# A change to a kernel

A Trainium2 kernel in raw Bass. Each change is traced through the code before it is run; then its result is given, and at the end why.

## The inputs

The reference program's inputs, by name, type and shape:

~~~text
x: float32 [64, 64, 128]
ctx_1024: float32 [64, 64, 128]
g_xattn: float32 [1]
g_ffn: float32 [1]
L0_xattn_ln1_g: float32 [128]
L0_xattn_ln1_b: float32 [128]
L0_xattn_ln2_g: float32 [128]
L0_xattn_ln2_b: float32 [128]
L0_xattn_Wq: float32 [128, 128]
L0_xattn_Wk: float32 [128, 128]
L0_xattn_Wv: float32 [128, 128]
L0_xattn_Wfc: float32 [128, 128]
L0_ffn_Wg: float32 [128, 8]
L0_ffn_Ws1: float32 [128, 256]
L0_ffn_Ws3: float32 [128, 256]
L0_ffn_Ws2: float32 [256, 128]
L0_ffn_We1: float32 [8, 128, 256]
L0_ffn_We3: float32 [8, 128, 256]
L0_ffn_We2: float32 [8, 256, 128]
~~~

## The kernel

This version passes the check below. Parts that the changes do not touch are left out, as marked.

~~~python
from contextlib import ExitStack
import concourse.bass as bass
from concourse import mybir
ALU = mybir.AluOpType
ACT = mybir.ActivationFunctionType
AX_X = mybir.AxisListType.X
F32 = mybir.dt.float32
F32R = mybir.dt.float32r
I32 = mybir.dt.int32
P = 128
EPS = 1e-5
def gated_attention_and_experts(nc, x, ctx_in, g_xattn, g_ffn, ln1_g, ln1_b, ln2_g, ln2_b,
                                wq, wk, wv, wfc, wg, ws1, ws3, ws2, we1, we3, we2, out, w_dram):
    B, L, D = x.shape
    E, _, F = we1.shape
    HEADS = 16
    HD = D // HEADS
    SCALE = float(HD) ** -0.5
    NT = B * L // P
    HG = HEADS // 4
    CG = HG * HD
    NE = E + 1
    FH = F // P
    CH = 4
    NC = NT // CH
    CT = CH * P
    UP = 2 * F
    EW = UP + FH * D
    WALL = NE * EW
    WSL = 2 * P
    SPLITS = WALL // WSL
    WS_FROM = NT - 1 - SPLITS
    T = B * L
    ROWS = CT
    SLOTS = (2 * T + E * (ROWS - 1)) // ROWS
    JMAX = T // ROWS
    DYN = SLOTS - E
    XROWS = (E - 1) * T + (DYN + 1) * ROWS
    XW = D + 2
    NOWHERE = 1000.0
    ZROWS = 8
    YROWS = 2 * T + SLOTS * ROWS
    XALL = -(-XROWS // (P * ZROWS)) * P * ZROWS
    WBUF = 3
    RING = 6
    XBUF = 4
    SHARED = NC
    BEFORE = 6
    LB = 4
    MVS = 4 * LB
    UNITS = SHARED + SLOTS
    GROUPS = [(0, 8), (8, 16), (16, 24), (24, 28), (28, 32)]
    NG = len(GROUPS)
    QW = 4 * HD
    QT = D // QW
    NHP = HEADS // 2
# ... lines 57 to 60 left out
    xs = nc.dram_tensor("expert_rows", (XALL, XW), F32).ap()
    ys = nc.dram_tensor("token_sums", (YROWS, D), F32).ap()
    with ExitStack() as stack:
        def sb(name, shape, dt=F32):
            return stack.enter_context(nc.sbuf_tensor(name, shape, dt))
        def sem(name):
            return stack.enter_context(nc.semaphore(name))
# ... lines 68 to 78 left out
        wg_raw = sb("wg_raw", [P, E])
# ... lines 80 to 111 left out
        xT_f32 = sb("xT_f32", [P, 2, D])
# ... lines 113 to 117 left out
        GT = max(z - a for a, z in GROUPS)
# ... lines 119 to 129 left out
        earlier = sb("earlier", [P, E, E])
# ... lines 131 to 157 left out
        def by_tile(v):
            return v.rearrange("p (t e) -> p t e", e=E)
        ps = stack.enter_context(nc.psum_tensor("ps", [P, 8, 512], F32))
# ... lines 161 to 174 left out
        p_logit = ps[:, 7, 2 * D:2 * D + NT * E].rearrange("p (t e) -> p t e", e=E)
# ... lines 176 to 198 left out
        k_out = sem("k_out")
# ... lines 200 to 213 left out
        fc_ready = sem("fc_ready")
# ... lines 215 to 222 left out
        w_split = sem("w_split")
        logits_ready = sem("logits_ready")
        gate_exp = sem("gate_exp")
        route = sem("route")
# ... lines 227 to 237 left out
        ranked = sem("ranked")
        pos_ready = sem("pos_ready")
        totals_ready = sem("totals_ready")
        slots_ready = sem("slots_ready")
# ... lines 242 to 259 left out
        FIRST, LAST = -3, NT + 5
        def attention_steps(step, first, unit):
            for t in range(FIRST, LAST + 1):
                step(t, t % 2)
                if t == NT:
                    first()
                if NT < t < LAST:
                    unit(t - NT - 1)
        EARLY = LAST - NT - 1
        def expert_units(unit):
            for n in range(EARLY, UNITS):
                unit(n)
        def within(i):
            return not isinstance(i, int) or 0 <= i < NT
        def reused(i, n=2):
            return not isinstance(i, int) or i >= n
        def up_bank(f, which):
            return 2 * (1 - f) + which
        def slot_of(n):
            return n - BEFORE if BEFORE <= n < BEFORE + SLOTS else None
        def chunk_of(n):
            return n if n < BEFORE else n - SLOTS
        def w_of(n, low):
            s = slot_of(n)
            if s is not None and s >= E:
                return (wbuf_lo if low else wbuf_hi)[:, (s - E) % WBUF, :]
            e = E if s is None else s
            return (w_lo if low else w_hi)[:, e * EW:(e + 1) * EW]
        def w_up(n, low, which, f):
            at = which * F + f * P
            return w_of(n, low)[:, at:at + P]
        def w_down(n, low, f):
            at = UP + f * D
            return w_of(n, low)[:, at:at + D]
        def x_chunk(n):
            return chunk_of(n) if slot_of(n) is None else slot_of(n) % 2
        def xT_tile(t, i):
            flat = t[:, :, :].rearrange("p c t -> p (c t)")
            return flat[:, i * P:(i + 1) * P] if isinstance(i, int) else flat[:, bass.ts(i, P)]
        def splits(t):
            return not isinstance(t, int) or WS_FROM <= t < WS_FROM + SPLITS
        def w_slice(t):
            t = t - WS_FROM
            return slice(t * WSL, (t + 1) * WSL) if isinstance(t, int) else bass.ts(t, WSL)
        GATE_STEP = [14, 22, 30, 34, None]
        COUNT_STEP = [16, 24, 32, 36, None]
        RANK_STEP = [17, 25, 33, 37, None]
        TAIL_UNIT = 4
        TURN_FROM = 1
        def turned_in(n):
            if n == BEFORE - 1:
                return [BEFORE, BEFORE + 1]
            return [n + 2] if n >= BEFORE and slot_of(n + 2) is not None else []
        def scatter_tiles(t):
            if 18 <= t < NT:
                return range(t - 18, t - 17)
            return {NT: [14], NT + 1: [15], NT + 2: [16, 17], NT + 3: [18, 19], NT + 4: [20, 21],
                    NT + 5: [22, 23]}.get(t, [])
        def x2_bank(t):
            return p_x2 if t <= NT else p_x2_turn if t == NT + 1 else p_x2_late
        IN_FROM = [0, 4, 8, 20]
        def stats_tiles(t):
            if t < 2:
                return {-2: [4, 5], -1: [6, 7], 0: [8, 9], 1: [10, 11]}.get(t, [])
            return [t + 10] if t + 10 < NT else []
        @block.sync
        def _(sp):
            for k, (i0, i1) in enumerate(zip(IN_FROM, IN_FROM[1:] + [NT])):
                sp.dma_start(c_sb[:, i0:i1, 0:D], ct[:, i0:i1, :]).then_inc(c_in[k], 16)
                sp.dma_start(x_sb[:, i0:i1, :], xt[:, i0:i1, :]).then_inc(x_in[k], 16)
                if k == 0:
                    sp.wait_ge(small_in, 16 * 7)
                    sp.wait_ge(w_in, 64)
            blocks = xs.rearrange("(n p r) d -> n p (r d)", p=P, r=ZROWS)
            def load_slice(j):
                if j >= RING:
                    sp.wait_ge(w_split, j - RING + 1)
                e, part = divmod(j, 3)
                if part < 2:
                    src = ((we1, we3)[part][e] if e < E else (ws1, ws3)[part])
                    to = w_raw[:, j % RING, :]
                else:
                    src = (we2[e] if e < E else ws2).rearrange("(h f) d -> f h d", f=P)
                    to = w_raw[:, j % RING, :].rearrange("p (h d) -> p h d", h=FH)
                sp.dma_start(to, src).then_inc(w_slice_in[j % RING], 16)
            def clear_rows(n):
                sp.dma_start(blocks[n], zeros[:, :]).then_inc(rows_zero, 16)
# ... lines 347 to 354 left out
            def load_rows(s):
                at = s * T if s < E else sp.value_load(slot_row[0:1, s - E:s - E + 1], min_val=0, max_val=XROWS - ROWS)
                if s >= XBUF:
                    sp.wait_ge(rows_lo, s - XBUF + 1)
                rows = xs[at:at + ROWS, :] if s < E else xs[bass.ds(at, ROWS), :]
                sp.dma_start(xrows[:, s % XBUF, :, :].rearrange("p k d -> p (k d)"),
                             rows.rearrange("(p r) d -> p (r d)", p=P)).then_inc(xrows_in[s % XBUF], 16)
            def load_weights(s):
                b = (s - E) % WBUF
                e = sp.value_load(slot_w[0:1, s - E:s - E + 1], min_val=0, max_val=(E - 1) * EW)
                if s - E >= WBUF:
                    sp.wait_ge(y_ready, BEFORE + s - WBUF + 1)
                for to, of in ((wbuf_hi, w_hi), (wbuf_lo, w_lo)):
                    sp.dma_start(to[:, b, :].bitcast(F32), of[:, bass.ds(e, EW)].bitcast(F32)).then_inc(wbuf_in[b], 16)
# ... lines 369 to 394 left out
        def _(pool):
# ... lines 396 to 411 left out
            pool.iota(order[:, :], [[-1, E]], base=E, channel_multiplier=0,
                      allow_small_or_imprecise_dtypes=True).then_inc(consts_ready, 1)
            pool.memset(minus_half[:, :, :], -0.5)
            pool.memset(eps[:, :, :], EPS).then_inc(scale_step, 1)
            pool.wait_ge(scale_step, 1)
            def tables():
# ... lines 418 to 420 left out
                pool.iota(c_sb[:, :, D].rearrange("p (c k) -> p c k", k=CH), [[CT, NC], [1, CH]], base=0,
                          channel_multiplier=CH, allow_small_or_imprecise_dtypes=True).then_inc(table_step, 1)
                pool.wait_ge(table_step, 1)
                pool.tensor_scalar(c_sb[:, :, D], c_sb[:, :, D], 1.0 / T, None, ALU.mult)
# ... lines 425 to 431 left out
                pool.iota(carry[:, 0, :], [[T // P, E]], base=0, channel_multiplier=0,
                          allow_small_or_imprecise_dtypes=True).then_inc(table_step, 1)
                pool.wait_ge(table_step, 2)
                pool.affine_select(out=not_before[:, :], in_=not_before[:, :], compare_op=ALU.is_ge, fill=0.0, base=0,
# ... lines 436 to 438 left out
                for n, t in begins.items():
                    pool.memset(t[:, :].rearrange("p (e t) -> p e t", e=E)[:, :, 0:1], 0.0)
                exact = dict(channel_multiplier=0, allow_small_or_imprecise_dtypes=True)
                pool.iota(steps512[:, :, :], [[T, E], [ROWS, JMAX - 1]], base=ROWS, **exact)
                pool.iota(slot_id[:, :], [[1, DYN]], base=0, **exact)
                pool.iota(slot_less[:, :], [[1, DYN]], base=1 - JMAX, **exact).then_inc(tables_ready, 1)
            def scatter(i):
                pool.wait_ge(pos_ready, 1 + [i < z for _, z in GROUPS].index(True))
                if i == 0:
                    pool.wait_ge(rows_zero, 16 * (XALL // (P * ZROWS)))
                for k in range(2):
                    pool.indirect_dma_start(out=xs, out_offset=bass.IndirectOffsetOnAxis(pos[:, k, i:i + 1], 0),
                                            in_=c_sb[:, i, :], in_offset=None).then_inc(scattered, 16)
            def scale_first(k, part):
                o = slice(k * LB % MVS, k * LB % MVS + LB)
                one = scale_in[:, o, 1]
                at = k * SC + 1
                if part == 0:
                    pool.wait_ge(aggr_done, (k + 1) * LB)
                    if k > 0:
# ... lines 459 to 461 left out
                    pool.tensor_tensor(one, var_eps[:, :, 1], minus_half[:, :, 1], ALU.pow).then_inc(scale_step, 1)
                if part == 1:
                    pool.wait_ge(scale_step, at + 2)
                    pool.tensor_tensor(var_x[:, :], mv[:, o, 1, 1], one, ALU.mult).then_inc(scale_step, 1)
# ... lines 466 to 468 left out
                    pool.tensor_tensor(var_x[:, :], var_x[:, :], eps[:, :, 0], ALU.add).then_inc(scale_step, 1)
                if part == 2:
                    pool.wait_ge(scale_step, at + 5)
                    pool.tensor_tensor(rstd_b[:, :], var_x[:, :], minus_half[:, :, 0], ALU.pow).then_inc(scale_step, 1)
                    pool.wait_ge(scale_step, at + 6)
                    pool.tensor_tensor(one, rstd_b[:, :], one, ALU.mult).then_inc(scale_step, 1)
                if part == 3:
                    pool.wait_ge(scale_step, at + 7)
                    pool.tensor_tensor(scale_in[:, o, 0], var_eps[:, :, 0], minus_half[:, :, 0],
                                       ALU.pow).then_inc(scale_ready, 1)
            SC = 7
            def step(t, b):
                m = 1 - b
                i = t + 1
                if within(i):
                    pool.wait_ge(k_out, i + 1)
                    if reused(i):
                        pool.wait_ge(s_ready, i - 1)
                    shape = [P, 2, HG, L]
                    pool.tensor_tensor(k_mask[:, m, :, :, :],
                                       k_st[:, m, :, :].unsqueeze(2).broadcast_to(shape),
                                       head_mask[:, :].unsqueeze(1).unsqueeze(3).broadcast_to(shape),
                                       ALU.mult).then_inc(k_masked, 1)
                i = t - 4
                if within(i):
                    pool.wait_ge(var2_done, i + 1)
                    pool.tensor_tensor(rstd2[:, b:b + 1], var2_eps[:, b:b + 1], minus_half[:, 0, 0:1],
                                       ALU.pow).then_inc(scale2_ready, 1)
                i = t - 5
                if within(i):
                    pool.wait_ge(xT_f32_ready, i + 1)
                    pool.tensor_tensor(xT_tile(xT_lo, i), xT_f32[:, m, :], xT_tile(xT_hi, i).bitcast(F32),
                                       ALU.subtract).then_inc(xT_lo_ready, 1)
                if splits(t):
                    pool.wait_ge(w_hi_ready, t - WS_FROM + 1)
                    s = w_slice(t)
                    pool.tensor_tensor(w_lo[:, s], w_raw[:, (t - WS_FROM) % RING, :], w_hi[:, s].bitcast(F32),
                                       ALU.subtract).then_inc(w_split, 1)
                if t == 0:
                    for part in range(4):
                        scale_first(1, part)
                if t >= 2 and (t + 6) // LB < NT // LB:
                    scale_first((t + 6) // LB, (t + 6) % LB)
                if t == 0:
                    tables()
                for i in scatter_tiles(t):
                    scatter(i)
            def scatter_sums(n):
                s = slot_of(n)
                pool.wait_ge(y_taken, n + 1)
                for k in range(CH):
                    pool.indirect_dma_start(out=ys, out_offset=bass.IndirectOffsetOnAxis(y_at[:, s, k:k + 1], 0),
                                            in_=yrows[:, s % 2, k * D:(k + 1) * D], in_offset=None).then_inc(
                                                ys_stored[s % 2], 16)
            def unit(n):
                if n == TAIL_UNIT:
                    for i in range(24, 28):
                        scatter(i)
                if n == TAIL_UNIT + 1:
                    for i in range(28, 32):
                        scatter(i)
                if n >= TURN_FROM and slot_of(n - 1) is not None:
                    scatter_sums(n - 1)
            for part in range(4):
                scale_first(0, part)
            attention_steps(step, lambda: None, unit)
            expert_units(unit)
        @block.scalar
        def _(act):
            for t, src in ((wq_sb, wq), (wk_sb, wk), (wv_sb, wv), (wfc_sb, wfc)):
                act.dma_start(t[:, :], src).then_inc(w_in, 16)
            for k, src in enumerate((ln1_g, ln1_b, ln2_g, ln2_b)):
                act.dma_start(ln_sb[:, k:k + 1], src.rearrange("(d a) -> d a", a=1)).then_inc(small_in, 16)
            for k, src in enumerate((g_xattn, g_ffn)):
                act.dma_start(gate_raw[:, k:k + 1], src.partition_broadcast(P)).then_inc(small_in, 16)
            act.dma_start(wg_raw[:, :], wg).then_inc(small_in, 16)
            act.wait_ge(small_in, 16 * 7)
            act.activation(gate[:, :], gate_raw[:, :], ACT.Tanh).then_inc(gate_ready, 1)
            def gate_exponentials(g):
                t0, t1 = GROUPS[g]
                if g > 0:
                    act.wait_ge(pos_ready, g)
                act.wait_ge(logits_ready, t1)
                act.activation(by_tile(gate_tmp[:, 0, 0:(t1 - t0) * E]), p_logit[:, t0:t1, :], ACT.Exp,
                               scale=-1.0).then_inc(gate_exp, 1)
            def step(t, b):
                m = 1 - b
                i = t - 1
                if within(i):
                    act.wait_ge(s_shifted, i + 1)
                    act.activation(prob[:, m, :, :], prob[:, m, :, :], ACT.Exp, scale=SCALE).then_inc(exp_done, 1)
                if within(t):
                    if isinstance(t, int) and t == 0:
                        act.wait_ge(v_static, 2)
                    if reused(t):
                        act.wait_ge(o_ready, t - 1)
                    for s in range(2):
                        r = slice(L * s, L * s + L)
                        last = act.activation(v_st[r, b, :, :, 0:3:2, HD * s:HD * s + HD].rearrange("p a j u d -> p (a j) u d"),
                                              p_v[r, :, :, :].rearrange("p a (j u) d -> p (a j) u d", u=2), ACT.Copy)
                    last.then_inc(v_out, 1)
                i = t + 1
                if within(i):
                    act.wait_ge(norm_turned, i + 1)
                    if reused(i):
                        act.wait_ge(qv_ready, i - 1)
                    act.activation(sT[:, m, :], p_in[:, 0, :], ACT.Identity, bias=ln_sb[:, 1:2], scale=ln_sb[:, 0:1])
                    act.activation(tT[:, m, :], p_in[:, 1, :], ACT.Identity, bias=ln_sb[:, 3:4],
                                   scale=ln_sb[:, 2:3]).then_inc(sT_ready, 1)
                if within(t + 1):
                    act.wait_ge(k_ready, t + 2)
                if t in GATE_STEP:
                    gate_exponentials(GATE_STEP.index(t))
                i = t + 1
                if within(i):
                    if reused(i):
                        act.wait_ge(k_masked, i - 1)
                    act.activation(k_st[:, m, :, :].rearrange("p s k -> p (s k)"), p_k, ACT.Copy).then_inc(k_out, 1)
                i = t - 1
                if within(i):
                    for half in range(2):
                        act.wait_ge(prob_turned, i * 2 + half + 1)
                        if reused(i) and half == 0:
                            act.wait_ge(o_ready, i - 1)
                        pairs = slice(half * NHP // 2, (half + 1) * NHP // 2)
                        act.activation(probT[:, m, pairs, :].rearrange("p h q -> p (h q)"), p_pT[:, half, :],
                                       ACT.Copy).then_inc(probT_done, 1)
                i = t + 1
                if within(i):
                    act.wait_ge(qv_ready, i + 1)
                    if reused(i):
                        act.wait_ge(s_ready, i - 1)
                    act.activation(qT[:, m, :], p_q, ACT.Copy).then_inc(q_out, 1)
                i = t - 5
                if within(i):
                    act.wait_ge(xn2_turned, i + 1)
                    act.activation(xT_tile(xT_hi, i), x2_bank(t), ACT.Copy)
                    if reused(i):
                        act.wait_ge(xT_lo_ready, i - 1)
                        act.wait_ge(logits_ready, i - 1)
                    act.activation(xT_f32[:, m, :], x2_bank(t), ACT.Copy).then_inc(xT_f32_ready, 1)
                if splits(t):
                    s = w_slice(t)
                    ring = (t - WS_FROM) % RING
                    act.wait_ge(w_slice_in[ring], 16 * ((t - WS_FROM) // RING + 1))
                    act.activation(w_hi[:, s], w_raw[:, ring, :], ACT.Copy).then_inc(w_hi_ready, 1)
            def silu(n):
                for f in range(FH):
                    act.wait_ge(g_ready, n * FH + f + 1)
                    if n > 0:
                        act.wait_ge(h_done, (n - 1) * FH + f + 1)
                    else:
                        act.wait_ge(o_ready, NT)
                    act.activation(act_g[:, f, :], ps[:, up_bank(f, 0), :], ACT.Silu).then_inc(silu_done, 1)
            def high(n):
                for f in range(FH):
                    act.wait_ge(h_done, n * FH + f + 1)
                    if n >= 2:
                        act.wait_ge(y_ready, n - 1)
                    act.activation(h_hi[:, n % 2, f, :], h[:, f, :], ACT.Copy).then_inc(h_hi_done, 1)
            def high_rows(n):
                act.wait_ge(rows_turned, slot_of(n) + 1)
                act.wait_ge(g_ready, (x_chunk(n) + 1 if slot_of(n) < 2 else n - 1) * FH)
                act.activation(xT_hi[:, x_chunk(n), :], ps[:, 7, :], ACT.Copy).then_inc(rows_hi, 1)
            def take_sums(n):
                act.wait_ge(y_ready, n + 1)
                if n >= 2:
                    act.wait_ge(y_turned, n - 1)
                act.activation(yT[:, n % 2, :], ps[:, 4 + n % 2, :], ACT.Copy).then_inc(yT_ready, 1)
            def unit(n):
                if n == 0:
                    high(0)
                if n == TAIL_UNIT:
                    gate_exponentials(NG - 1)
                if n == BEFORE - 1:
                    take_sums(n)
                    for slot in turned_in(n):
                        high_rows(slot)
                    silu(n + 1)
                    high(n + 1)
                    return
                if n + 1 < UNITS:
                    silu(n + 1)
                    for slot in turned_in(n):
                        high_rows(slot)
                    high(n + 1)
                take_sums(n)
            def scale_sums():
                for c in range(NC):
                    act.wait_ge(got[c], 16 * 2)
                    if c == 0:
                        act.wait_ge(shares_ready, 1)
                    for i in range(c * CH, (c + 1) * CH):
                        last = act.activation(got1[:, i, :], got1[:, i, :], ACT.Copy, scale=top1[:, i:i + 1])
                    last.then_inc(scaled, 1)
            attention_steps(step, lambda: silu(0), unit)
            expert_units(unit)
            scale_sums()
        @block.vector
        def _(dve):
# ... lines 669 to 671 left out
            for s in range(2):
                last = dve.memset(head_ones[L * s:L * s + L, 0:3:2, HD * s:HD * s + HD], 1.0)
            last.then_inc(v_static, 1)
            count = [0]
            def then(instruction):
                count[0] += 1
                instruction.then_inc(route, 1)
                dve.wait_ge(route, count[0])
            def routing(g, part):
                t0, t1 = GROUPS[g]
                tiles, m = slice(t0, t1), t1 - t0
                full = [P, m, E]
                gt, gt2, pick1, pick2, key = (by_tile(gate_tmp[:, k, 0:m * E]) for k in range(5))
                late = order[:, :].unsqueeze(1).broadcast_to(full)
                def spread(v):
                    return v.unsqueeze(2).broadcast_to(full)
                def turned(v):
                    return v[:, 0:E * m].rearrange("p (e t) -> p t e", e=E)
                def pick(scores, top, picked):
                    then(dve.tensor_tensor(key, scores, spread(top), ALU.is_equal))
                    then(dve.tensor_tensor(key, key, late, ALU.mult))
                    then(dve.tensor_reduce(rank[:, tiles], key, AX_X, ALU.max))
                    then(dve.tensor_tensor(picked, key, spread(rank[:, tiles]), ALU.is_equal))
                if part == 0:
                    if g == 0:
                        then(dve.tensor_scalar(gate3[:, :], gate[:, 1:2], 1.0 / 3.0, None, ALU.mult))
                        dve.wait_ge(tables_ready, 1)
                        dve.wait_ge(consts_ready, 2)
                    dve.wait_ge(gate_exp, g + 1)
                    then(dve.tensor_scalar(gt, gt, 1.0, None, ALU.add))
                    then(dve.reciprocal(gt, gt))
                    then(dve.tensor_reduce(top1[:, tiles], gt, AX_X, ALU.max))
                if part == 1:
                    pick(gt, top1[:, tiles], pick1)
                if part == 2:
                    dve.tensor_scalar(c_sb[:, tiles, D + 1], rank[:, tiles], -1.0, float(E + 1), ALU.mult, ALU.add)
                    then(dve.scalar_tensor_tensor(out=gt2, in0=pick1, scalar=-4.0, in1=gt, op0=ALU.mult, op1=ALU.add))
                    then(dve.tensor_reduce(top2[:, tiles], gt2, AX_X, ALU.max))
                if part == 3:
                    pick(gt2, top2[:, tiles], pick2)
                if part == 4:
                    if g > 0:
                        dve.wait_ge(ranked, g)
                    then(dve.tensor_tensor(turned(chosen), pick1, pick2, ALU.add))
                    then(dve.tensor_tensor_scan(out=so_far[:, 0:E * m], data0=begins[m][:, :],
                                                data1=chosen[:, 0:E * m], initial=0.0, op0=ALU.mult, op1=ALU.add))
                    sums = so_far[:, 0:E * m].rearrange("p (e t) -> p e t", e=E)[:, :, m - 1]
                    dve.tensor_tensor(carry[:, g + 1, :], carry[:, g, :], sums, ALU.add).then_inc(counted, 1)
            def places(g):
                t0, t1 = GROUPS[g]
                tiles, m = slice(t0, t1), t1 - t0
                both = [P, 2, m, E]
                picks = gate_tmp[:, 2:4, 0:m * E].rearrange("p k (t e) -> p k t e", e=E)
                at = gate_tmp[:, 0:2, 0:m * E].rearrange("p k (t e) -> p k t e", e=E)
                dve.wait_ge(ranked, g + 1)
                then(dve.tensor_tensor(at, p_rank[:, 0:E * m].rearrange("p (e t) -> p t e", e=E).unsqueeze(1)
                                       .broadcast_to(both), picks, ALU.mult))
                then(dve.tensor_reduce(place_of[:, :, 0:m], at, AX_X, ALU.add))
                dve.tensor_copy(pos[:, :, tiles], place_of[:, :, 0:m]).then_inc(pos_ready, 1)
            def shares():
                then(dve.tensor_tensor(share[:, :], top1[:, :], top2[:, :], ALU.add))
                then(dve.reciprocal(share[:, :], share[:, :]))
                then(dve.tensor_scalar(share[:, :], share[:, :], gate3[:, 0:1], None, ALU.mult))
                dve.tensor_tensor(top1[:, :], top1[:, :], share[:, :], ALU.mult)
                dve.tensor_tensor(top2[:, :], top2[:, :], share[:, :], ALU.mult).then_inc(shares_ready, 1)
            def slot_table():
                def over(v, shape, axis):
                    return v.unsqueeze(axis).broadcast_to(shape)
                dve.wait_ge(totals_ready, 1)
                then(dve.tensor_tensor(cmp_j[:, :, :], over(p_totals, [P, E, JMAX - 1], 2),
# ... lines 742 to 753 left out
                then(dve.tensor_tensor(slot_at[:, :], slot_at[:, :], slot_c[:, :], ALU.subtract))
                dve.tensor_scalar(slot_row[:, :], slot_at[:, :], float(ROWS), None, ALU.mult).then_inc(slots_ready, 1)
            def normalise(i, b):
                if within(i):
                    dve.wait_ge(scale_ready, i // LB + 1)
                    if reused(i):
                        dve.wait_ge(norm_turned, i - 1)
                    o = i % MVS
                    dve.tensor_scalar(norm[:, b, 0, :], c_sb[:, i, 0:D], mv[:, o, 0, 0:1], scale_in[:, o, 0:1],
                                      ALU.subtract, ALU.mult)
                    dve.tensor_scalar(norm[:, b, 1, :], x_sb[:, i, :], mv[:, o, 1, 0:1], scale_in[:, o, 1:2],
                                      ALU.subtract, ALU.mult).then_inc(norm_ready, 1)
            def first_stats(tiles):
                for j, i in enumerate(tiles):
                    if i in IN_FROM:
                        dve.wait_ge(c_in[IN_FROM.index(i)], 16)
                        dve.wait_ge(x_in[IN_FROM.index(i)], 16)
                    if i >= 2:
                        dve.wait_ge(aggr_done, i - 1)
                    dve.bn_stats(stats[:, i % 2, 0, :], c_sb[:, i, 0:D])
                    dve.bn_stats(stats[:, i % 2, 1, :], x_sb[:, i, :]).then_inc(stats_done, 1)
            def first_aggregates(tiles):
                for i in tiles:
                    dve.wait_ge(stats_done, i + 1)
                    dve.bn_aggr(mv[:, i % MVS, 0, :], stats[:, i % 2, 0, :])
                    dve.bn_aggr(mv[:, i % MVS, 1, :], stats[:, i % 2, 1, :]).then_inc(aggr_done, 1)
            def step(t, b):
                m = 1 - b
                for g, last in enumerate(COUNT_STEP):
                    if last is not None and last - 1 <= t <= last:
                        for part in (range(0, 3) if t < last else range(3, 5)):
                            routing(g, part)
                i = t - 3
                norm_first = isinstance(t, int) and t < 1
                if norm_first:
                    normalise(t + 2, b)
                if within(t):
                    dve.wait_ge(s_ready, t + 1)
                    if reused(t):
                        dve.wait_ge(prob_turned, (t - 1) * 2)
                    dve.tensor_reduce(row_max[:, b, :], p_s, AX_X, ALU.max).then_inc(max_done, 1)
                    dve.wait_ge(max_done, t + 1)
                    if within(i):
                        dve.wait_ge(x2_ready, i + 1)
                        if reused(i, 1):
                            dve.wait_ge(aggr2_done, i)
                    dve.tensor_tensor(prob[:, b, :, :], p_s,
                                      row_max[:, b, :].unsqueeze(2).broadcast_to([P, HEADS, L]),
                                      ALU.subtract).then_inc(s_shifted, 1)
                elif within(i):
                    dve.wait_ge(x2_ready, i + 1)
                    dve.wait_ge(aggr2_done, i)
                if within(i):
                    dve.bn_stats(stats2[:, :], x_sb[:, i, :]).then_inc(stats2_done, 1)
                first_stats(stats_tiles(t))
                if not norm_first:
                    normalise(t + 2, b)
                i = t - 4
# ... lines 812 to 816 left out
                if within(i):
                    dve.wait_ge(fc_ready, i + 1)
                if t in RANK_STEP:
                    places(RANK_STEP.index(t))
                if within(i):
                    if isinstance(i, int) and i == 0:
                        dve.wait_ge(gate_ready, 1)
                    dve.scalar_tensor_tensor(out=x_sb[:, i, :], in0=p_out, scalar=gate[:, 0:1], in1=x_sb[:, i, :],
# ... lines 825 to 843 left out
                if within(i):
                    dve.wait_ge(aggr2_done, i + 1)
                    dve.tensor_scalar(var2_eps[:, m:m + 1], mv2[:, m, 1:2], EPS, None, ALU.add).then_inc(var2_done, 1)
            def hidden(n):
                for f in range(FH):
# ... lines 849 to 859 left out
            def low_rows(n):
# ... lines 861 to 864 left out
                dve.scalar_tensor_tensor(out=second[:, s % 2, :], in0=xrows[:, s % XBUF, :, D + 1],
                                         scalar=float(s + 1) if s < E else slot_e[:, s - E:s - E + 1],
                                         in1=xrows[:, s % XBUF, :, D], op0=ALU.not_equal,
                                         op1=ALU.add).then_inc(second_found, 1)
# ... lines 869 to 874 left out
            def add_sums(n):
                dve.wait_ge(y_turned, n + 1)
                s = slot_of(n)
                if s is None:
                    c = chunk_of(n)
                    to = x_sb[:, c * CH:(c + 1) * CH, :].rearrange("p t d -> p (t d)")
                    dve.scalar_tensor_tensor(out=to, in0=ps[:, 6, :], scalar=gate3[:, 0:1], in1=to, op0=ALU.mult,
                                             op1=ALU.add).then_inc(y_taken, 1)
                else:
                    if s >= 2:
                        dve.wait_ge(ys_stored[s % 2], 64 * (s // 2))
                    dve.tensor_copy(yrows[:, s % 2, :], ps[:, 6, :]).then_inc(y_taken, 1)
            def unit(n):
                if n == TAIL_UNIT:
                    for part in range(5):
                        routing(NG - 1, part)
                if n == TAIL_UNIT + 1:
                    places(NG - 1)
                    slot_table()
                if n == BEFORE:
                    shares()
                if n == BEFORE - 1:
                    add_sums(n - 1)
                for slot in turned_in(n):
                    low_rows(slot)
                if n + 1 < UNITS:
                    hidden(n + 1)
                if n >= TURN_FROM and n != BEFORE - 1:
                    add_sums(n - 1)
            def combine():
                for c in range(NC):
# ... lines 906 to 908 left out
                    for i in range(c * CH, (c + 1) * CH):
                        last = dve.scalar_tensor_tensor(out=x_sb[:, i, :], in0=got2[:, i, :], scalar=top2[:, i:i + 1],
                                                        in1=x_sb[:, i, :], op0=ALU.mult, op1=ALU.add)
                    last.then_inc(first_added, 1)
                    dve.wait_ge(first_added, c + 1)
                    dve.wait_ge(scaled, c + 1)
# ... lines 915 to 924 left out
        def _(pe):
            pe.wait_ge(consts_ready, 1)
            pe.wait_ge(w_in, 64)
            def count_before(g):
                t0, t1 = GROUPS[g]
                m = (t1 - t0) * E
                pe.wait_ge(counted, g + 1)
                pe.matmul(p_rank[:, 0:m], not_before[:, :], chosen[:, 0:m], start=True, stop=False)
                pe.matmul(p_rank[:, 0:m], ones[:, :], so_far[:, 0:m], start=False, stop=False)
                pe.matmul(p_rank[:, 0:m].rearrange("p (e t) -> p e t", e=E), ones[:, :],
                          carry[:, g, :].unsqueeze(2).broadcast_to([P, E, t1 - t0]), start=False,
                          stop=True).then_inc(ranked, 1)
            def step(t, b):
                m = 1 - b
# ... lines 939 to 944 left out
                if within(t):
                    pe.wait_ge(q_out, t + 1)
                    pe.wait_ge(k_masked, t + 1)
                    if reused(t, 1):
                        pe.wait_ge(s_shifted, t)
                def scores(part, done):
                    for g in range(2):
                        for s in range(2):
                            c = slice(CG * (2 * g + part), CG * (2 * g + part) + CG)
                            o = slice(L * s, L * s + L)
                            last = pe.matmul(ps[o, 2 + g, HG * L * part:HG * L * (part + 1)], qT[c, b, o],
                                             k_mask[c, b, s, :, :].rearrange("p h k -> p (h k)"), start=True, stop=True)
                    last.then_inc(done, 1)
                if within(t):
                    scores(0, half_scored)
                if within(i):
                    if within(t - 6):
                        pe.wait_ge(xT_f32_ready, t - 5)
                    if reused(i, 1):
                        pe.wait_ge(sT_ready, i)
                    pe.wait_ge(norm_ready, i + 1)
                    pe.transpose(p_in[:, 0, :], norm[:, m, 0, :], ident[:, :])
                    pe.transpose(p_in[:, 1, :], norm[:, m, 1, :], ident[:, :]).then_inc(norm_turned, 1)
                if within(t):
                    pe.wait_ge(half_scored, t + 1)
                    scores(1, s_ready)
                if within(t - 3) or within(t - 6):
                    pe.wait_ge(x2_ready, min(t - 2, NT) if isinstance(t, int) else t - 2)
                i = t - 6
                if within(i):
                    pe.wait_ge(xT_f32_ready, i + 1)
                    if t > NT and t in GATE_STEP:
                        pe.wait_ge(gate_exp, GATE_STEP.index(t) + 1)
                    pe.matmul(p_logit[:, i, :], xT_f32[:, b, :], wg_raw[:, :], start=True,
                              stop=True).then_inc(logits_ready, 1)
                if t in RANK_STEP:
                    count_before(RANK_STEP.index(t))
                i = t + 1
                if within(i):
                    pe.wait_ge(sT_ready, i + 1)
                    if reused(i, 1):
                        pe.wait_ge(k_out, i)
                    pe.matmul(p_k, wk_sb[:, :], sT[:, m, :], start=True, stop=True).then_inc(k_ready, 1)
                i = t - 1
                if within(i):
                    pe.wait_ge(exp_done, i + 1)
                    flat = prob[:, m, :, :].rearrange("p h k -> p (h k)")
                    for half in range(2):
                        if reused(i, 1):
                            pe.wait_ge(probT_done, i * 2 - 1 + half)
                            if half == 0:
                                pe.wait_ge(inv_done, i)
                        for hp in range(half * NHP // 2, (half + 1) * NHP // 2):
                            last = pe.transpose(ps[:, 4 + half, (hp % 4) * P:(hp % 4 + 1) * P],
                                                flat[:, hp * P:(hp + 1) * P], ident[:, :])
                        last.then_inc(prob_turned, 1)
                i = t + 1
                if within(i):
                    if reused(i, 1):
                        pe.wait_ge(v_out, i)
                    pe.matmul(p_q, wq_sb[:, :], tT[:, m, :], start=True, stop=True)
                    for s in range(2):
                        for o in range(2):
                            last = pe.matmul(p_v[L * o:L * o + L, s, :, :], sT[:, m, L * s:L * s + L],
                                             wv_sb[:, :].rearrange("p (h o d) -> p o h d", o=2, d=HD)[:, o, :, :],
                                             start=True, stop=True)
                    last.then_inc(qv_ready, 1)
                i = t - 2
                if within(i):
                    pe.wait_ge(attn_ready, i + 1)
                    if within(t + 1):
                        pe.wait_ge(k_out, t + 2)
                    pe.matmul(p_out, attnT[:, b, :], wfc_sb[:, :], start=True, stop=True).then_inc(fc_ready, 1)
                i = t - 5
                if within(i):
                    pe.wait_ge(xn2_ready, i + 1)
                    if not within(t + 1) and reused(i, 1):
                        pe.wait_ge(xT_f32_ready, i)
                    if isinstance(t, int) and t == NT + 1:
                        pe.wait_ge(attn_ready, NT)
                    pe.transpose(x2_bank(t), c_sb[:, i, 0:D], ident[:, :]).then_inc(xn2_turned, 1)
                i = t - 1
                if within(i):
                    pe.wait_ge(v_out, i + 1)
                    pe.wait_ge(probT_done, i * 2 + 2)
                    if reused(i, 1):
                        pe.wait_ge(attn_ready, i)
                    for u in range(2):
                        for j in range(QT):
                            last = pe.matmul(p_sumT[QW * j:QW * j + QW, :],
                                             head_ones[:, u:u + 2, :].rearrange("p k d -> p (k d)"),
                                             probT[:, m, 2 * j + u, :], start=u == 0, stop=u == 1)
                    last.then_inc(sums_ready, 1)
                    for a in range(2):
                        q = slice(L * a, L * a + L)
                        for u in range(2):
                            for j in range(QT):
                                last = pe.matmul(p_oT[QW * j:QW * j + QW, q],
                                                 v_st[:, m, a, j, u:u + 2, :].rearrange("p k d -> p (k d)"),
                                                 probT[:, m, 2 * j + u, q], start=u == 0, stop=u == 1)
                    last.then_inc(o_ready, 1)
            def up_half(n, f):
                c = x_chunk(n)
                for which, done in ((1, u_ready), (0, g_ready)):
                    if n > 0:
                        pe.wait_ge(h_done if which else silu_done, (n - 1) * FH + f + 1)
                    o = ps[:, up_bank(f, which), :]
                    pe.matmul(o, w_up(n, False, which, f), xT_hi[:, c, :], start=True, stop=False)
                    pe.matmul(o, w_up(n, False, which, f), xT_lo[:, c, :], start=False, stop=False)
                    pe.matmul(o, w_up(n, True, which, f), xT_hi[:, c, :], start=False, stop=True).then_inc(done, 1)
            def up(n):
                s = slot_of(n)
                if s is None:
                    pe.wait_ge(xT_lo_ready, (chunk_of(n) + 1) * CH)
                else:
                    pe.wait_ge(rows_lo, s + 1)
                    if s >= E:
                        pe.wait_ge(wbuf_in[(s - E) % WBUF], 32 * ((s - E) // WBUF + 1))
                for f in range(FH):
                    up_half(n, f)
            def down(n):
                m = n % 2
                for f in range(FH):
                    pe.wait_ge(low_done, n * FH + f + 1)
                    if f == 0 and n >= 2:
                        pe.wait_ge(yT_ready, n - 1)
                    o = ps[:, 4 + m, :]
                    hi = h_hi[:, m, f, :]
                    pe.matmul(o, w_down(n, False, f), hi, start=f == 0, stop=False)
                    pe.matmul(o, w_down(n, True, f), hi, start=False, stop=False)
                    last = pe.matmul(o, w_down(n, False, f), h_lo[:, m, f, :], start=False, stop=f == FH - 1)
                last.then_inc(y_ready, 1)
            def turn_rows(n):
                s = slot_of(n)
                pe.wait_ge(xrows_in[s % XBUF], 16 * (s // XBUF + 1))
                if s > 0:
                    pe.wait_ge(rows_lo, s)
                else:
                    pe.wait_ge(slots_ready, 1)
                for k in range(CH):
                    last = pe.transpose(ps[:, 7, k * P:(k + 1) * P], xrows[:, s % XBUF, k, 0:D], ident[:, :])
                last.then_inc(rows_turned, 1)
            def turn_sums(n):
                pe.wait_ge(yT_ready, n + 1)
                if n == 0:
                    pe.wait_ge(xT_f32_ready, NT - 3)
                else:
                    pe.wait_ge(y_taken, n)
                for k in range(CH):
                    last = pe.transpose(ps[:, 6, k * P:(k + 1) * P], yT[:, n % 2, k * P:(k + 1) * P], ident[:, :])
                last.then_inc(y_turned, 1)
            def first():
                pe.wait_ge(xT_f32_ready, NT - 4)
                up_half(0, 1)
            def unit(n):
                if n == TAIL_UNIT + 1:
                    pe.wait_ge(gate_exp, NG)
                    pe.wait_ge(counted, NG)
                    pe.matmul(p_totals, ones[:, :], carry[:, NG, :], start=True, stop=True).then_inc(totals_ready, 1)
                    count_before(NG - 1)
                if n == BEFORE - 1:
                    down(n)
                    turn_sums(n - 1)
                for slot in turned_in(n):
                    turn_rows(slot)
                if n + 1 < UNITS:
                    up(n + 1)
                if n != BEFORE - 1:
                    down(n)
                    if n >= TURN_FROM:
                        turn_sums(n - 1)
# ... lines 1116 to 1118 left out
_INS = ['x', 'ctx_1024', 'g_xattn', 'g_ffn', 'L0_xattn_ln1_g', 'L0_xattn_ln1_b', 'L0_xattn_ln2_g', 'L0_xattn_ln2_b',
        'L0_xattn_Wq', 'L0_xattn_Wk', 'L0_xattn_Wv', 'L0_xattn_Wfc', 'L0_ffn_Wg', 'L0_ffn_Ws1', 'L0_ffn_Ws3',
        'L0_ffn_Ws2', 'L0_ffn_We1', 'L0_ffn_We3', 'L0_ffn_We2']
_OUTS = [((64, 64, 128), 'float32')]
def kernel(**inputs):
# ... lines 1124 to 1129 left out
    for name in _INS:
        a = _np.ascontiguousarray(inputs[name])
        arrays[f"in_{name}_dram"] = a
        args.append(nc.dram_tensor(f"in_{name}_dram", a.shape, _mybir.dt.from_np(a.dtype), kind="ExternalInput").ap())
    for i, (shape, dtype) in enumerate(_OUTS):
        dt = _mybir.dt.from_np(_np.dtype(dtype))
        args.append(nc.dram_tensor(f"out_{i}_dram", shape, dt, kind="ExternalOutput").ap())
    args.append(nc.dram_tensor("routing_weights", (32, 8, 128), _mybir.dt.float32).ap())
# ... lines 1138 to 1142 left out
~~~

## The check

Each version is built for the chip and then run in the instruction-level simulator with its race detector on. The run must end, and the outputs must be finite and agree with the reference within bounds. A version can fail by a data race, a semaphore race, a deadlock, NaN or inf, wrong values, a read of memory that it has not written, or a refusal by the build. The simulator fills memory that was never written with NaN and refuses most reads of bytes that still belong to an earlier tile.

## Change 1, to the kernel above

~~~diff
--- before.py
+++ after.py
@@ -301,9 +301,9 @@
         def w_slice(t):
             t = t - WS_FROM
             return slice(t * WSL, (t + 1) * WSL) if isinstance(t, int) else bass.ts(t, WSL)
-        GATE_STEP = [14, 22, 30, 34, None]
-        COUNT_STEP = [16, 24, 32, 36, None]
-        RANK_STEP = [17, 25, 33, 37, None]
+        GATE_STEP = [13, 21, 29, 33, None]
+        COUNT_STEP = [14, 22, 30, 34, None]
+        RANK_STEP = [15, 23, 31, 35, None]
         TAIL_UNIT = 4
         TURN_FROM = 1
         def turned_in(n):
@@ -311,10 +311,10 @@
                 return [BEFORE, BEFORE + 1]
             return [n + 2] if n >= BEFORE and slot_of(n + 2) is not None else []
         def scatter_tiles(t):
-            if 18 <= t < NT:
-                return range(t - 18, t - 17)
-            return {NT: [14], NT + 1: [15], NT + 2: [16, 17], NT + 3: [18, 19], NT + 4: [20, 21],
-                    NT + 5: [22, 23]}.get(t, [])
+            if 15 <= t < NT:
+                return range(t - 15, t - 14)
+            return {NT: [17, 18], NT + 1: [19, 20], NT + 2: [21, 22], NT + 3: [23, 24], NT + 4: [25, 26],
+                    NT + 5: [27]}.get(t, [])
         def x2_bank(t):
             return p_x2 if t <= NT else p_x2_turn if t == NT + 1 else p_x2_late
         IN_FROM = [0, 4, 8, 20]
@@ -521,9 +521,6 @@
                                             in_=yrows[:, s % 2, k * D:(k + 1) * D], in_offset=None).then_inc(
                                                 ys_stored[s % 2], 16)
             def unit(n):
-                if n == TAIL_UNIT:
-                    for i in range(24, 28):
-                        scatter(i)
                 if n == TAIL_UNIT + 1:
                     for i in range(28, 32):
                         scatter(i)
@@ -577,8 +574,6 @@
                                    scale=ln_sb[:, 2:3]).then_inc(sT_ready, 1)
                 if within(t + 1):
                     act.wait_ge(k_ready, t + 2)
-                if t in GATE_STEP:
-                    gate_exponentials(GATE_STEP.index(t))
                 i = t + 1
                 if within(i):
                     if reused(i):
@@ -599,6 +594,8 @@
                     if reused(i):
                         act.wait_ge(s_ready, i - 1)
                     act.activation(qT[:, m, :], p_q, ACT.Copy).then_inc(q_out, 1)
+                if t in GATE_STEP:
+                    gate_exponentials(GATE_STEP.index(t))
                 i = t - 5
                 if within(i):
                     act.wait_ge(xn2_turned, i + 1)
@@ -780,8 +777,8 @@
             def step(t, b):
                 m = 1 - b
                 for g, last in enumerate(COUNT_STEP):
-                    if last is not None and last - 1 <= t <= last:
-                        for part in (range(0, 3) if t < last else range(3, 5)):
+                    if t == last:
+                        for part in range(5):
                             routing(g, part)
                 i = t - 3
                 norm_first = isinstance(t, int) and t < 1
~~~

### Trace

1. The hunks in order.
 - Schedule constants: GATE_STEP becomes 13, 21, 29, 33; COUNT_STEP 14, 22, 30, 34; RANK_STEP 15, 23, 31, 35. These place work on `gate_tmp`, `p_logit`, `p_rank`, `gate_exp`, `counted`, `ranked`, `pos_ready`.
 - `scatter_tiles`: tiles start at step 15 instead of 18, with new lists for steps 32 to 37. Touches `pos`, `c_sb`, `xs`, `rows_zero`, `scattered`.
 - Pool `unit`: the loop over tiles 24 to 27 at TAIL_UNIT goes.
 - Scalar `step`: `gate_exponentials` moves from before the `k_st` copy to after the `qT` copy. Touches bank 7 reads, `gate_exp`, `k_out`, `q_out`.
 - Vector `step`: all five routing parts run in one step, `t == last`.

2. Shapes. `out` is (64, 64, 128), so T = 4096, D = 128, NT = 32 and LAST = 37. `routing_weights` suggests E = 8, and `p_logit` then fills columns 256 to 511 of bank 7. The group ends are 8, 16, 24, 28, 32.

3. Scatter coverage. Steps 15 to 31 give tiles 0 to 16. Steps 32 to 37 give 17-18, 19-20, 21-22, 23-24, 25-26 and 27. Unit 5 gives 28 to 31. All 32 tiles appear once, so removing the loop over 24 to 27 loses nothing.

4. Does each scatter find its positions? `scatter(i)` waits for `pos_ready` at 1 plus the group index. Tile 0 at step 15 needs 1, from `places(0)` at vector step 15. Tile 8 at step 23 needs 2, from step 23. Tile 16 at step 31 needs 3, from step 31. Tile 24 at step 35 needs 4, from step 35. The waits match the new steps. `pos_ready` follows the routing write of column D+1 on the same vector queue, through several `then` waits, so the row data is complete too.

5. Scatter 0 also waits for `rows_zero` at its full count, now three steps earlier. The interleaving of `clear_rows` with `load_slice` on the sync queue is left out, so whether those clears depend on later pool splits cannot be settled here.

6. Vector routing in one step. At step 14, part 0 waits for `gate_exp` 1, which scalar step 13 gives. Parts 1 to 4 keep their order. Part 4 for g = 1 at step 22 waits for `ranked` 1, produced by the tensor queue at step 15. For g = 3 at step 34 it waits for `ranked` 3, from step 31. The merge itself adds no backward wait.

7. Ranks: tensor step 15 runs `count_before(0)`, which waits for `counted` 1 from vector step 14. `places(0)` at vector step 15 waits for `ranked` 1. At step 35 the same holds with `counted` 4 from step 34 and `ranked` 4. Each producer is one step earlier or in the same step with no printed return edge. `gate_tmp` reuse is held by `if g > 0: act.wait_ge(pos_ready, g)`: g = 1 at 21 needs `places(0)` at 15, and g = 3 at 33 needs `places(2)` at 31.

8. Scalar gate step, first trip. At step 13, `gate_exponentials(0)` waits for `logits_ready` 8. The tensor queue writes logit i = t - 6 = 7 in step 13, before the q and v matmuls that raise `qv_ready` to 15. The scalar queue has already waited for `qv_ready` i + 1 = 15, so eight logits exist. The tensor test `t > NT and t in GATE_STEP` is false at 13, so nothing holds that matmul. This closes.

9. Middle trips. Step 21 needs 16 logits and tensor step 21 writes i = 15. Step 29 needs 24 and step 29 writes i = 23, again with `t > NT` false. Both close.

10. Last trip in the attention steps, t = 33. `GATE_STEP.index(33)` is 3, so the scalar queue runs `gate_exponentials(3)` with t1 = 28. It executes `act.wait_ge(logits_ready, t1)`, a wait for 28, and only then the Exp that raises `gate_exp` from 3 to 4.
 What does the tensor queue do at 33? i = 27 is within range. The lines are `if t > NT and t in GATE_STEP: pe.wait_ge(gate_exp, GATE_STEP.index(t) + 1)`, followed by `pe.matmul(p_logit[:, i, :] ...).then_inc(logits_ready, 1)`. Now 33 > 32 and 33 is in the list, so the queue waits for `gate_exp` 4 before writing logit 27.

11. Semaphore values at that point. Tensor steps 6 to 32 wrote logits 0 to 26, so `logits_ready` is 27. `gate_exp` is 3 after scalar steps 13, 21 and 29. The scalar queue needs `logits_ready` 28, which only the logit matmul behind the tensor wait provides. The tensor queue needs `gate_exp` 4, which only the Exp behind the scalar wait provides.
 Can either be met from elsewhere? The printed increments are the only ones; the next `gate_exp` increment is in unit 4, behind the same scalar queue, and the next logit is at tensor step 34. The cycle is closed.
 In the old schedule t was 34: the tensor queue had issued i = 27 at step 33 and held back only i = 28, so the scalar wait for 28 could be met. The place of the wait was not adjusted to the new step.

12. The moved Exp and bank 7. Previously it preceded the `k_st` copy, so `pe.wait_ge(k_out, t + 2)` before the `p_out` matmul also covered the Exp. Now `k_out` and even `q_out` are raised before it, and at step 13 no wait printed before `p_out` follows `gate_exp`. The Trainium skill's PSUM page says two engines on one bank and quadrant collide even at different bytes, reads against reads included. Does `p_out` share bank 7 with `p_logit`? The definitions of `p_out` and `p_k` are left out. The wait for `x2_ready` before the logit matmul hints that they share it, which would expose the Exp from step 13 to the `p_out` write and to the vector read of `p_out`. The hint is not proof, and this stays a possible fault.

13. Weighing. The circular wait at t = 33 holds on every schedule and needs only printed lines. The possible bank 7 conflict from step 13 would come earlier, but rests on an unseen layout. The `rows_zero` timing is a further unseen place, and a fault there would also be a hang. The forecast is that the tensor queue (`gate_exp` 4) and the scalar queue (`logits_ready` 28) stop on each other, and the run does not end.

Verdict before the run: it deadlocks (chance of passing: 2 in 100).

### Result

The version failed with a data race.

~~~text
PsumBankConflict: PSUM bank conflict (core 0): Activation READ(ps) and the earlier PE WRITE(ps) both use PSUM bank 7, partitions 0-31, and nothing orders them: the earlier instruction is PE instruction #652 and engine Activation is only synchronized with PE instructions through #651.
Prior Instruction I-6062 :  PE Matmult wait:S[k_out]>=15 out=[dt.float32@ps_set+3584:[[4096, 128], [1, 128]]] in=[dt.float32@wfc_sb_set:[[128, 128], [1, 128]], dt.float32@attnT_set+128:[[256, 128], [1, 128]]] start_tensor_calc=True stop_tensor_calc=True tile_size=(128, 128) tile_position=(0, 0)  update:S[fc_ready]++1
Current Instruction I-2011 : ACT Activation wait:S[logits_ready]>=8 out=[dt.float32@gate_tmp_set:[[320, 128], [1, 64]]] in=[dt.float32@ps_set+3840:[[4096, 128], [1, 64]], 0, -1, 0] func=ActivationFunctionType.Exp  update:S[gate_exp]++1
~~~

## Trying a fix

Step 12 found it: PE I-6062, the p_out matmul with only `k_out` 15, meets ACT I-2011, the step 13 Exp, in bank 7. That matmul needs `gate_exp`, which also replaces step 10's circular wait; `places` at 35 likely exposes bank 7 too.

~~~diff
--- before.py
+++ after.py
@@ -971,10 +971,10 @@
                 if within(i):
                     pe.wait_ge(xT_f32_ready, i + 1)
-                    if t > NT and t in GATE_STEP:
-                        pe.wait_ge(gate_exp, GATE_STEP.index(t) + 1)
                     pe.matmul(p_logit[:, i, :], xT_f32[:, b, :], wg_raw[:, :], start=True,
                               stop=True).then_inc(logits_ready, 1)
                 if t in RANK_STEP:
                     count_before(RANK_STEP.index(t))
+                    if t > NT:
+                        pe.wait_ge(pos_ready, RANK_STEP.index(t) + 1)
                 i = t + 1
                 if within(i):
@@ -1012,4 +1012,6 @@
                     if within(t + 1):
                         pe.wait_ge(k_out, t + 2)
+                    if t in GATE_STEP:
+                        pe.wait_ge(gate_exp, GATE_STEP.index(t) + 1)
                     pe.matmul(p_out, attnT[:, b, :], wfc_sb[:, :], start=True, stop=True).then_inc(fc_ready, 1)
                 i = t - 5
~~~

Each attention-step Exp now precedes `p_out`, and its logits and `qv_ready` come earlier on the tensor queue, so no cycle forms; at 33 logit 27 goes first. The `pos_ready` 4 wait at 35 keeps later transposes and logits behind the vector read of `p_rank`, after `ranked` 4 is raised. The main risk is scatter 0 waiting for `rows_zero` at step 15, with the clears left out; the bank of `p_rank` is also unseen. Chance of passing: 77 in 100.

The patched version passed the check.

The run confirms that the patched version ends, without a race report and with right values; it was not run on a chip. The patch cures the fault: the `p_out` matmul again waits for the Exp, as it did before the change through `k_out`. "only `k_out` 15" is false: `pe.wait_ge(attn_ready, i + 1)` stands there too. At 33 no `qv_ready` is awaited. The `pos_ready` wait guesses at left-out banks, and no run tested it alone.

## Why change 1 failed

The deciding rule comes from the Trainium skill's PSUM page: accesses by two engines to one bank and quadrant must be ordered, whatever the columns. Before the change the Exp stood ahead of the `k_st` copy on the strict FIFO scalar queue, so the `k_out` wait covered both. A chip can be harmed too: the page gives `PSUM_COLLISION`, status 1004 and wrong read data when the two overlap.

The trace in hindsight. Step 12 found the exposed pair but left it as "not proof", and step 13 ranked it below the deadlock. The definition of `p_out` is left out, but the message settles the layout: the matmul writes from element 3584 and the Exp reads from element 3840, and both lie in bank 7, which begins at 7 * 512 = 3584. The printed waits already carried the inference. `pe.wait_ge(k_out, t + 2)` stands before a matmul whose operands do not use `k_st`. At steps 33 to 37 `p_k` is no longer written, yet `x2_ready` is still awaited just before the logit matmul, whose operands are `xT_f32` and `wg_raw`. Bank sharing between `p_out` and `p_logit` explains that wait, and the conflict at step 13 precedes anything at 33.

The cycle of steps 10 and 11 follows from the code. It was not run, because the conflict stopped the simulator first. The patched version drops the `gate_exp` wait ahead of the logit matmul and issues logit 27 first, so it does not have that cycle. Step 12's further exposure, to the vector read of `p_out`, was not run either; that read follows `fc_ready`, so the new `gate_exp` wait ahead of `p_out` covers it at steps 13, 21, 29 and 33. At 33 `within(t + 1)` is false and no `k_out` wait is made, so there the Exp needs the `gate_exp` wait even when it stands before the `k_st` copy.

Step 7 checked the waits that feed `places(3)` and not what the tensor queue writes after `count_before(3)`. In the old step 37 no transpose followed `count_before(3)`, while in step 35 the one for i = 30 does. The `pos_ready` wait holds it back. Whether `p_rank` and `p_x2_late` share a bank is not printed, and no run tested this pair without that wait.

To carry over. When a PSUM read moves past an instruction whose semaphore another engine awaits, list the PSUM accesses of other engines which that semaphore releases and compare banks and quadrants, not columns. Where a bank definition is missing, a wait with no operand reason is evidence of a shared bank.
